# A change to a kernel

A Trainium2 kernel in raw Bass. Each change is traced through the code before it is run; then its result is given, and at the end why.

## The inputs

From the reference program:

~~~python
kernel_name = 'mk_gnn_preln_d1_gnn_r8_af5081'
_drawn_inputs = setup_inputs
def setup_inputs(seed: int=0):
    np.random.seed(seed)
    _w = jnp.asarray
    def _rec_inputs():
        import jax
        import jax.numpy as jnp
        _gk = jax.random.key(seed)
        x = -0.000202 + 1 * jax.random.normal(jax.random.fold_in(_gk, 1), (12500, 128), jnp.float32)
        src = jax.random.randint(jax.random.fold_in(_gk, 2), (200000,), 0, 12500, jnp.int32)
        dst = jax.random.randint(jax.random.fold_in(_gk, 3), (200000,), 0, 12500, jnp.int32)
        _o = jnp.argsort(dst, stable=True)
        src = src[_o]
        dst = dst[_o]
        return (x, src, dst)
    x, src, dst = _rec_inputs()
    def _L0_gnn_setup():
        import jax, jax.numpy as jnp
        import numpy as np
        N, E, F, H, L = (6250, 75000, 128, 128, 5)
        key = jax.random.key(seed)
        ks = jax.random.split(key, 16)
        s = 1.0 / np.sqrt(H)
        u = lambda k, shape: jax.random.uniform(k, shape, jnp.float32, -s, s)
        return {'x': jax.random.normal(ks[0], (N, F), jnp.float32), 'edge_index': jax.random.randint(ks[1], (2, E), 0, N, jnp.int64), 'enc_w1': u(ks[2], (H, F)), 'enc_b1': u(ks[3], (H,)), 'enc_w2': u(ks[4], (H, H)), 'enc_b2': u(ks[5], (H,)), 'conv_w': u(ks[6], (L, H, H)), 'gru_wih': u(ks[7], (3 * H, H)), 'gru_whh': u(ks[8], (3 * H, H)), 'gru_bih': u(ks[9], (3 * H,)), 'gru_bhh': u(ks[10], (3 * H,)), 'dec_w1': u(ks[11], (H, H)), 'dec_b1': u(ks[12], (H,)), 'dec_w2': u(ks[13], (F, H)), 'dec_b2': u(ks[14], (F,))}
    _L0_gnn_all = _L0_gnn_setup()
    _L0_gnn_in = {k: v for k, v in _L0_gnn_all.items() if k in ('enc_w1', 'enc_b1', 'enc_w2', 'enc_b2', 'conv_w', 'gru_wih', 'gru_whh', 'gru_bih', 'gru_bhh', 'dec_w1', 'dec_b1', 'dec_w2', 'dec_b2')}
    del _L0_gnn_all
    return {'x': x, 'src': src, 'dst': dst, 'L0_gnn_enc_w1': _L0_gnn_in['enc_w1'], 'L0_gnn_enc_b1': _L0_gnn_in['enc_b1'], 'L0_gnn_enc_w2': _L0_gnn_in['enc_w2'], 'L0_gnn_enc_b2': _L0_gnn_in['enc_b2'], 'L0_gnn_conv_w': _L0_gnn_in['conv_w'], 'L0_gnn_gru_wih': _L0_gnn_in['gru_wih'], 'L0_gnn_gru_whh': _L0_gnn_in['gru_whh'], 'L0_gnn_gru_bih': _L0_gnn_in['gru_bih'], 'L0_gnn_gru_bhh': _L0_gnn_in['gru_bhh'], 'L0_gnn_dec_w1': _L0_gnn_in['dec_w1'], 'L0_gnn_dec_b1': _L0_gnn_in['dec_b1'], 'L0_gnn_dec_w2': _L0_gnn_in['dec_w2'], 'L0_gnn_dec_b2': _L0_gnn_in['dec_b2']}
def setup_inputs(seed=0):
    import zlib
    import numpy as np
    out = dict(_drawn_inputs(seed))
    spreads = {}
    factors = {'L0_gnn_enc_w1': 3.444,
     'L0_gnn_enc_b1': 5.835,
     'L0_gnn_enc_w2': 3.867,
     'L0_gnn_enc_b2': 9.198,
     'L0_gnn_conv_w': 4.2,
     'L0_gnn_gru_wih': 2.715,
     'L0_gnn_gru_whh': 21.298,
     'L0_gnn_gru_bih': 200.0,
     'L0_gnn_gru_bhh': 200.0,
     'L0_gnn_dec_b1': 8.0,
     'L0_gnn_dec_b2': 4.985}
    for name, (base, spread) in spreads.items():
        noise = np.random.default_rng([zlib.crc32(name.encode()), seed]).standard_normal(out[name].shape)
        drawn = base * np.exp(spread * noise) if base else spread * noise
        out[name] = jnp.asarray(drawn.astype(out[name].dtype))
    for name, factor in factors.items():
        out[name] = (out[name] * factor).astype(out[name].dtype)
    return out
~~~

## The kernel

This version passes the check below. Parts that the changes do not touch are left out, as marked.

~~~python
from contextlib import ExitStack
import concourse.bass as bass
from concourse import mybir
P = 128
F32 = mybir.dt.float32
F32R = mybir.dt.float32r
BF16 = mybir.dt.bfloat16
FP16 = mybir.dt.float16
U8 = mybir.dt.uint8
U16 = mybir.dt.uint16
I16 = mybir.dt.int16
I32 = mybir.dt.int32
ALU = mybir.AluOpType
ACT = mybir.ActivationFunctionType
AX_X = mybir.AxisListType.X
N_NODES = 12500
N_EDGES = 200000
LAYERS = 5
H = 128
EPS = 1e-5
X_PARTS = 4
CHUNK = 512
J = CHUNK // P
CHUNKS = -(-N_NODES // CHUNK)
LAST = CHUNKS - 1
LAST_J = -(-(N_NODES - LAST * CHUNK) // P)
NODES_PAD = LAST * CHUNK + LAST_J * P
BLOCKS = NODES_PAD // P
TILES = -(-N_EDGES // P)
GT = 8
GROUPS = -(-TILES // GT)
GROUP_NODES = NODES_PAD // GROUPS
TILE_NODES = GROUP_NODES // GT
MARGIN = 64
ROWS = P
WINDOW = GROUP_NODES + 2 * MARGIN
PLACE = 2 * H
OLD = WINDOW - GROUP_NODES
STEPS = CHUNK // GROUP_NODES
ITER_TILES = STEPS * GT
TAIL_GROUPS = GROUPS - LAST * STEPS
SLOTS = 4
TILE_COLS = CHUNKS * ITER_TILES
# ... lines 44 to 50 stand in the diff
STRIP_UNITS = PIECES * len(UNITS)
RING_UNITS = 2 * len(UNITS)
PORTIONS = PIECES // 2
PORTION = 2 * PIECE
AHEAD, FRONT, LIGHT = 6, 12, 7
FIRST_BUILT, FIRST_STRIP, FIRST_PORTION = 6, 9, 0
SUB = 4
SUBS = DENSE_CHUNKS * CHUNK // SUB
SET = 4
SET_PAIRS = SET // 2
PAIR_NODES = 2 * SUB
CHUNK_PAIRS = CHUNK // PAIR_NODES
CHUNK_SETS = CHUNK_PAIRS // SET_PAIRS
ALL_PAIRS = DENSE_CHUNKS * CHUNK_PAIRS
SETS = DENSE_CHUNKS * CHUNK_SETS
EIGHTH = 64
EIGHTHS = CHUNK // EIGHTH
HALF = EIGHTH // 2
EIGHTH_PAIRS = EIGHTH // PAIR_NODES
ALL_EIGHTHS = DENSE_CHUNKS * EIGHTHS
ROW = PIECE * EIGHTH
COUNT_BANKS = 3
G_LAST = 7
HOTS = 2
KEYS = BLOCKS * SUB
KEY_SETS = CHUNK // SUB
GRAIN = 16
WIN_ROWS = N_EDGES // GRAIN + 8
FIRST_COLS = -(-TILE_COLS // P)
KEY_BANKS = -(-2 * DENSE_CHUNKS * P // CHUNK)
def cuts(n, parts):
    return [(n * i + parts - 1) // parts for i in range(parts + 1)]
X_AT = cuts(LAST, X_PARTS)
assert GROUP_NODES * GROUPS == NODES_PAD and GROUPS % SLOTS == 0 and STEPS == 2 * SLOTS and TAIL_GROUPS == SLOTS
assert PLACE + WINDOW + ROWS // 2 <= CHUNK
assert MARGIN <= GROUP_NODES and TILE_NODES * GT == GROUP_NODES and FIRST_DENSE < DENSE_CHUNKS
assert PIECE * PIECES == BLOCKS and PIECES % 2 == 0 and KEYS <= CHUNK and KEYS < 2048
assert LAST % (2 * X_PARTS) == 0 and ALL_EIGHTHS % 2 == 0 and SET == 4
W_FOLD, W_HH, W_ENC1, W_ENC2, W_DEC1, W_DEC2 = 0, 3, 7, 8, 10, 11
W_CONV = (9, 6, 12, 13, 14)
W_BLOCKS = 15
W_LATER = 7
B_ENC1, B_ENC2, B_IH, B_HH, B_DEC1 = 0, 1, 2, 5, 8
B_COLS = 9
R, Z, N = 0, 1, 2
DUMP_ROWS = P
G_STEPS = 11
N_LOADS = 4
N_EDGE_LOADS = 4
N_CONSTS = 14
N_FLAGS = 5
def tiles_of(c, s):
    return min(GT, TILES - (c * STEPS + s) * GT) if isinstance(c, int) else GT
def in_turn(a, b):
    n = len(a) + len(b)
    both = [(len(a) and (2 * i + 1) * n / len(a), True, x) for i, x in enumerate(a)]
    both += [(len(b) and (2 * i + 1) * n / len(b), False, x) for i, x in enumerate(b)]
    return [(first, x) for _, first, x in sorted(both)]
def in_stages(*stages, between=None):
    for number in range(CHUNKS + len(stages) - 1):
        for s in reversed(range(len(stages))):
            chunk = number - s
            if stages[s] and 0 <= chunk <= LAST:
                stages[s](chunk, LAST_J if chunk == LAST else J)
        if between:
            between(number)
def wait(engine, semaphore, value):
    if not isinstance(value, int) or value > 0:
        engine.wait_ge(semaphore, value)
class Stage:
    def __init__(self, layer):
        self.layer = layer
        self.first = layer == 0
        self.dense = FIRST_DENSE if self.first else DENSE_CHUNKS
        self.c0 = self.dense
        self.gathered_chunks = LAST - self.dense
        self.steps = GROUPS - self.dense * STEPS
        self.n_pieces = self.dense * PIECES
        self.end = self.steps - LIGHT
        first, end = (self.c0 - 1, STEPS - 1), (LAST, TAIL_GROUPS - 1)
        self.groups = [divmod(g, STEPS) for g in range(first[0] * STEPS + first[1], end[0] * STEPS + end[1] + 1)]
        self.halves = 2 * (end[0] + 1) - (2 * first[0] + first[1] // SLOTS)
        self.staged = end[0] + 1 - first[0]
        self.moves = LAST - self.c0
        self.old_loads = (CHUNKS, 0) if self.first else (self.dense + 1, self.gathered_chunks)
        earlier = [Stage(n) for n in range(layer)]
        self.v = layer * CHUNKS
        self.group = sum(len(e.groups) for e in earlier) - (first[0] * STEPS + first[1])
        self.half = sum(e.halves for e in earlier) - (2 * first[0] + first[1] // SLOTS)
        self.iteration = sum(e.staged for e in earlier) - first[0]
        self.moved = sum(e.moves for e in earlier)
        self.move0 = self.moved - self.c0
        self.strips = sum(e.dense for e in earlier)
        self.old = [sum(e.old_loads[i] for e in earlier) for i in range(2)]
        self.tiles_before = [sum(tiles_of(c, s) for e in earlier for c, s in e.groups if s % SLOTS == slot) for slot in range(SLOTS)]
        self.spread_gru()
    def sets_to(self, step):
        if step < FIRST_BUILT:
            return -(-CHUNK_SETS * (step + 1) // FIRST_BUILT)
        return min(SETS, CHUNK_SETS - (CHUNK_SETS - SETS) * (step + 1 - FIRST_BUILT) // (self.end - FIRST_BUILT))
    def units_to(self, step):
        all_units = self.dense * STRIP_UNITS
        return max(0, min(all_units, -(-all_units * (step + 1 - FIRST_STRIP) // (self.end - FIRST_STRIP))))
    def widened_to(self, step):
        if step < FIRST_STRIP - 1:
            return 0
        return min(self.dense * STRIP_UNITS, self.units_to(step) + len(UNITS))
    def pieces_to(self, step):
        if step >= self.end:
            return self.n_pieces + (0 if self.layer == LAYERS - 1 else min(AHEAD, step + 1 - self.end))
        if self.first:
            return self.units_to(step) // len(UNITS)
        return FRONT - (FRONT - self.n_pieces) * (step + 1) // self.end
    def pieces_at(self, step):
        before = AHEAD if step < 0 else self.pieces_to(step - 1)
        return [divmod(m, PIECES) for m in range(before, self.pieces_to(step))]
    def strip_end(self, i):
        return next(t for t in range(-1, self.steps) if self.pieces_to(t) >= (i + 1) * PIECES)
    def spread_gru(self):
        ready = [(self.strip_end(i) + 2, i) for i in range(self.dense)]
        ready += [((d + 1) * STEPS + (2 if d < self.gathered_chunks - 1 else 1), self.dense + d) for d in range(self.gathered_chunks)]
        self.gru_at, at = {}, -3
        for step, chunk in sorted(ready) + [(self.steps, LAST)]:
            at = self.gru_at[chunk] = max(step, at + 3)
        self.order = sorted(self.gru_at, key=lambda chunk: self.gru_at[chunk])
        for i in range(self.dense - 1):
            assert self.gru_at[i] + 1 <= self.strip_end(i + 1)
        assert self.gru_at[LAST - 1] + 3 == self.gru_at[LAST] == self.steps
    def active(self, step):
        return [(chunk, step - self.gru_at[chunk] + 1) for chunk in self.order if 1 <= step - self.gru_at[chunk] + 1 <= G_LAST]
    def gathered(self, c, s):
        if not isinstance(c, int):
            at = self.c0 + 1
            return c * (2 * 16 * GT) + (self.gathered(at, s) - at * 2 * 16 * GT)
        slot = s % SLOTS
        return 16 * (self.tiles_before[slot] + sum(tiles_of(*g) for g in self.groups if g <= (c, s) and g[1] % SLOTS == slot))
    def number_of(self, chunk):
        return self.order.index(chunk)
    def late_portion(self):
        return (self.dense * J - 1) // PORTION
    def piece(self, i, p):
        if not self.first and isinstance(i, int) and i == 0:
            late = (Stage(self.layer - 1).late_portion(), PORTIONS - 1)
            order = [portion for portion in range(PORTIONS) if portion not in late] + list(late)
            return 2 * order[p // 2] + p % 2
        return p
    def unit(self, i, p, u):
        return (i + self.strips) * STRIP_UNITS + (p * len(UNITS) + u)
    def pieces_loaded(self, i, p):
        return (i + self.strips) * (16 * PIECES // 2) + 16 * (p // 2 + 1)
    def old_loaded(self, d, kind):
        return d * 16 + 16 * (self.old[kind] + 1)
def gnn(nc, x, src, dst, dst_next, firsts, group_firsts, dst_rows, windows, weights, biases, dec_b2, out):
    table = [nc.dram_tensor(f"table{i}", (NODES_PAD, 2 * H), F32, kind="Internal").ap() for i in range(2)]
    folded = nc.dram_tensor("folded", (LAYERS, P, 3 * H), F32, kind="Internal").ap()
    states = nc.dram_tensor("states", (CHUNKS, P, CHUNK), F32, kind="Internal").ap()
    adjacency = nc.dram_tensor("adjacency", (DENSE_CHUNKS, P, PIECES, EIGHTHS * ROW), U8, kind="Internal").ap()
    keys = nc.dram_tensor("keys", (P, 2 * SUBS), F32, kind="Internal").ap()
    sums = nc.dram_tensor("sums", (NODES_PAD + DUMP_ROWS, H), F32, kind="Internal").ap()
    def chunk_rows(rows, c, j):
        if j == J:
            return rows[0:LAST * CHUNK, :].rearrange("(c j p) f -> c p j f", p=P, j=J)[c, :, :, :]
        return rows[LAST * CHUNK:NODES_PAD, :].rearrange("(j p) f -> p j f", p=P)
    def by_tile(tile, j, f=H):
        return tile[:, 0:j * f].rearrange("p (j f) -> p j f", f=f)
    ctx = ExitStack()
    with ctx:
        def sb(name, shape, dt=F32):
            return ctx.enter_context(nc.sbuf_tensor(name, shape, dt))
        def ps(name):
            return ctx.enter_context(nc.psum_tensor(name, [P, CHUNK], F32))
        def sem(name):
            return ctx.enter_context(nc.semaphore(name))
        w = sb("w", [P, W_BLOCKS * H])
        b = sb("b", [P, B_COLS])
        b_rz = sb("b_rz", [P, 2])
        b2_all = sb("b2_all", [P, H])
        ones_all = sb("ones_all", [P, P])
        ones_bf = sb("ones_bf", [P, 1], BF16)
        identity = sb("identity", [P, P])
        src_all = sb("src_all", [P, TILE_COLS], I16)
        dst_rel = sb("dst_rel", [P, TILE_COLS], BF16)
        numbers = sb("numbers", [P, WINDOW], BF16)
        place_cols = sb("place_cols", [P, GROUP_COLS])
        flags = sb("flags", [P, N_FLAGS])
        n_outside = sb("n_outside", [1, 1], I32)
        src_stage = sb("src_stage", [P, ITER_TILES], I32)
        dst_stage = sb("dst_stage", [P, ITER_TILES])
        rows = sb("rows", [P, H])
        place = sb("place", [P, WINDOW])
        running = sb("running", [P, SUM_COLS])
        chunk_sum = sb("chunk_sum", [P, CHUNK])
        strip_sum = sb("strip_sum", [P, CHUNK])
        h_old = [sb("h_old0", [P, CHUNK]), sb("h_old1", [P, CHUNK])]
        gate_r = sb("gate_r", [P, CHUNK])
        gate_z = sb("gate_z", [P, CHUNK])
        gate_n = sb("gate_n", [P, CHUNK])
        diff = sb("diff", [P, CHUNK])
        h_new = sb("h_new", [P, CHUNK])
        pre_n = gate_r
        table_stage = sb("table_stage", [P, J * 2 * H])
        by_half = table_stage[:, :].bitcast(F32R).rearrange("p (j i f) -> p j i f", i=2, f=H)
        first_states = [h_new, chunk_sum]
        relu_h, decT = gate_n, diff
        out_stage = table_stage[:, 0:CHUNK]
        x_stage = table_stage[:, CHUNK:2 * CHUNK]
        x_norm, xT, encT = gate_r, gate_z, gate_n
        early_room = ExitStack()
        room = early_room.enter_context(nc.sbuf_tensor("room", [P, ROOM + HOT_ROOM], F32))
        early_room.close()
        parts = sb("parts", [P, BLOCKS, 2, H], F32R)
        counts = sb("counts", [P, 2, PIECE, CHUNK], F32R)
        raw = sb("raw", [P, 2, EIGHTHS, ROW], U8)
        messages = sb("messages", [P, SLOTS, GT, 2, H], F32R)
        selection = sb("selection", [P, 2, GT, ROWS], F32R)
        taken = [0]
        def carve(elements, dt=F32, size=4):
            at = taken[0]
            taken[0] += (elements * size + 3) // 4
            assert taken[0] <= ROOM
            piece = room[:, at:taken[0]]
            return piece if dt is F32 else piece.bitcast(dt)
        first_room = carve(NODES_PAD + DUMP_ROWS)
        x_rows = first_room[:, 0:NODES_PAD]
        zeros = first_room
        dst_f = carve(TILE_COLS)
        stats = carve(BLOCKS * 6).rearrange("p (k s) -> p k s", s=6)
# ... lines 278 to 420 left out
        parts_loaded = [sem(f"parts_loaded{i}") for i in range(PORTIONS)]
# ... lines 422 to 444 left out
        def choose(engine, general, first_layer, layers):
# ... lines 446 to 448 left out
            with engine.Else():
                first_layer(Stage(0))
                for layer in range(1, LAYERS):
                    layers(Stage(layer))
        @block.sync
        def _(sp):
# ... lines 455 to 457 left out
                a, e = X_AT[i] * J, (X_AT[i + 1] * J if i < X_PARTS - 1 else BLOCKS)
                sp.dma_start(x_rows[:, a * H:e * H].rearrange("p (k f) -> p k f", f=H),
                             x[a * P:e * P, :].rearrange("(k p) f -> p k f", p=P)).then_inc(x_loaded[i], 16)
            def turn(count):
                if not isinstance(count, int):
                    sp.sem_inc(turns[3], 1)
            def store_state(c, j, ready, count):
                sp.wait_ge(ready, count)
                turn(count)
                sp.dma_start(states[c, :, 0:j * P], h_new[:, 0:j * P]).then_inc(state_stored, 16)
            def store_table(t, u, c, j):
                sp.wait_ge(table_out, u + 1)
                turn(u)
                sp.dma_start(chunk_rows(table[t], c, j), by_tile(table_stage, j, 2 * H)).then_inc(table_stored, 16)
            def load_x(n, c, j):
                wait(sp, out_ready, n)
                turn(n)
                sp.dma_start(by_tile(x_stage, j), chunk_rows(x, c, j)).then_inc(x_again, 16)
            def store_out(n, c, j):
                sp.wait_ge(out_ready, n + 1)
                turn(n)
                sp.dma_start(chunk_rows(out, c, j), by_tile(out_stage, j)).then_inc(out_stored, 16)
            sp.wait_ge(fold_out, LAYERS)
            sp.dma_start(folded.rearrange("l p e -> p l e"), fold_stage).then_inc(fold_stored, 16)
            sp.wait_ge(fold_stored, 16)
            def load_fold(layer):
                if layer > 0:
                    sp.wait_ge(gates_ps, 4 * CHUNKS * layer)
                sp.dma_start(w[:, W_FOLD * H:(W_FOLD + 3) * H], folded[layer, :, :]).then_inc(fold_loaded, 16)
            load_fold(0)
            for c in range(CHUNKS):
                j = LAST_J if c == LAST else J
                sp.wait_ge(h0_ready, c + 1)
                sp.dma_start(states[c, :, 0:j * P], first_states[c % 2][:, 0:j * P]).then_inc(first_states_stored[c % 2], 16)
                sp.wait_ge(table_out, c + 1)
                sp.dma_start(chunk_rows(table[0], c, j), by_tile(first_stages[c % 2], j, 2 * H)).then_inc(first_tables_stored[c % 2], 16)
            for u in range(2):
                sp.wait_ge(first_states_stored[u], 16 * ((CHUNKS + 1 - u) // 2))
                sp.wait_ge(first_tables_stored[u], 16 * ((CHUNKS + 1 - u) // 2))
            sp.sem_inc(state_stored, 16 * CHUNKS)
            sp.sem_inc(table_stored, 16 * CHUNKS)
            def load_old(c, j, buffer, last_use):
                if last_use is not None:
                    sp.wait_ge(gru, 5 * last_use + 3)
                    turn(last_use)
                sp.dma_start(h_old[buffer][:, 0:j * P], states[c, :, 0:j * P]).then_inc(h_loaded[buffer], 16)
            def new_state(layer, v, n, c, j):
                if layer < LAYERS - 1:
                    store_state(c, j, gru, 5 * v + 5)
                else:
                    load_x(n, c, j)
            def new_table(layer, v, n, c, j):
                if layer < LAYERS - 1:
                    store_table((layer + 1) % 2, v + CHUNKS, c, j)
                else:
                    store_out(n, c, j)
            def store_eighth(e):
                sp.wait_ge(counts_out, (e + 1) * EIGHTH_PAIRS)
                c, q = divmod(e, EIGHTHS)
                sp.dma_start(adjacency[c, :, :, q * ROW:(q + 1) * ROW], eighth_rows[:, e % 2, :, :]).then_inc(counts_stored[e % 2], 16)
            def load_keys(c):
                wait(sp, hot, (c - 1) * CHUNK_SETS)
                sp.dma_start(chunk_keys[c % 2].rearrange("p (i s) -> p i s", i=2),
                             keys.rearrange("p (i c s) -> c p i s", i=2, s=KEY_SETS)[c, :, :, :]).then_inc(keys_loaded[c % 2], 16)
            def load_piece(k, i, p):
                wait(sp, expanded, (i + k.strips) * STRIP_UNITS + (p - 2) * len(UNITS) + len(UNITS))
                if k.first and p == 0:
                    for u in range(2):
                        sp.wait_ge(counts_stored[u], 16 * (i + 1) * EIGHTHS // 2)
                sp.dma_start(raw[:, p % 2, :, :].rearrange("p q e -> p (q e)"), adjacency[i, :, k.piece(i, p), :]).then_inc(raw_loaded[p % 2], 16)
            def load_portion(layer, portion, stored):
                sp.wait_ge(table_stored, 16 * (CHUNKS * layer + stored + 1))
                a = portion * PORTION
                sp.dma_start(parts[:, a:a + PORTION, :, :].rearrange("p k i f -> p k (i f)").bitcast(F32),
                             table[layer % 2][a * P:(a + PORTION) * P, :].rearrange("(k p) f -> p k f", p=P)).then_inc(parts_loaded[portion], 16)
            def last_chunk_of(portion):
                return min(LAST, ((portion + 1) * PORTION - 1) // J)
            def next_portion(k, portion):
                if k.layer < LAYERS - 1:
                    sp.wait_ge(unit_used, (k.strips + k.dense - 1) * STRIP_UNITS + (portion + 1) * 2 * len(UNITS))
                    stored = max(k.number_of(c) for c in range(portion * PORTION // J, last_chunk_of(portion) + 1))
                    load_portion(k.layer + 1, portion, stored)
            def next_portions(k, step):
                late = k.late_portion()
                for portion in range(PORTIONS - 1):
                    used = (k.dense - 1) * PIECES + 2 * portion + 2
                    if portion != late and k.pieces_to(step - 2) < used <= k.pieces_to(step - 1):
                        next_portion(k, portion)
                if step == k.gru_at[k.dense - 1] + 5:
                    next_portion(k, late)
            def first_layer(k):
                following = Stage(1)
                def load_after(i, p):
                    i, p = divmod(i * PIECES + p + 2, PIECES)
                    if i < k.dense:
                        load_piece(k, i, p)
                    else:
                        load_piece(following, i - k.dense, p)
                sp.wait_ge(state_stored, 16 * CHUNKS)
                sp.wait_ge(keys_out, KEY_BANKS)
                sp.dma_start(keys, edge_keys).then_inc(keys_stored, 16)
                sp.wait_ge(keys_stored, 16)
                load_keys(0)
                load_keys(1)
                sp.wait_ge(key_cols_there, 1)
                load_old(k.order[0], J, 0, None)
                def states_and_tables(step):
                    for chunk, t in k.active(step):
                        n, j = k.order.index(chunk), LAST_J if chunk == LAST else J
                        if t == 4:
                            if n + 1 < CHUNKS:
                                after = k.order[n + 1]
                                load_old(after, LAST_J if after == LAST else J, 0, n)
                            new_state(0, n, None, chunk, j)
                        if t == 5:
                            new_table(0, n, None, chunk, j)
                def after_unit(n):
                    n += len(UNITS)
                    if n < k.dense * STRIP_UNITS and n % len(UNITS) == len(UNITS) - 1:
                        load_after(*divmod(n // len(UNITS), PIECES))
                def after_set(m):
                    done = (m + 1) * SET_PAIRS
                    if done % EIGHTH_PAIRS == 0:
                        store_eighth(done // EIGHTH_PAIRS - 1)
                    if (m + 1) % CHUNK_SETS == 0 and 2 <= (m + 1) // CHUNK_SETS + 1 < DENSE_CHUNKS:
                        load_keys((m + 1) // CHUNK_SETS + 1)
                for step in range(k.steps):
                    work = in_turn(range(k.units_to(step - 1), k.units_to(step)), range(k.sets_to(step - 1), k.sets_to(step)))
                    if not work:
                        states_and_tables(step)
                    for at, (is_unit, n) in enumerate(work):
                        if at == min(2, len(work) - 1):
                            states_and_tables(step)
                        if is_unit:
                            after_unit(n)
                        else:
                            after_set(n)
                    if 0 <= step - FIRST_PORTION < PORTIONS:
                        load_portion(0, step - FIRST_PORTION, LAST)
                    if step == FIRST_STRIP - 1:
                        load_piece(k, 0, 0)
                        load_piece(k, 0, 1)
                        load_after(0, 0)
                    if step >= k.end:
                        for i, p in k.pieces_at(step):
                            load_after(i, p)
                    if step == k.end + 1:
                        sp.wait_ge(built, ALL_PAIRS)
                        sp.dma_start(w[:, W_DEC1 * H:(W_DEC2 + 1) * H], weights[:, W_DEC1 * H:(W_DEC2 + 1) * H]).then_inc(weights_again, 16)
                    next_portions(k, step)
                for step in range(k.steps, k.steps + G_LAST):
                    states_and_tables(step)
                load_fold(1)
                next_portion(k, PORTIONS - 1)
            def layers(k):
                layer, c0 = k.layer, k.c0
                last_layer = layer == LAYERS - 1
                following = None if last_layer else Stage(layer + 1)
                def load_after(i, p):
                    i, p = divmod(i * PIECES + p + 2, PIECES)
                    if i < DENSE_CHUNKS:
                        load_piece(k, i, p)
                    elif following:
                        load_piece(following, i - DENSE_CHUNKS, p)
                def states_and_tables(step):
                    for chunk, t in k.active(step):
                        v, n, j = k.v + k.order.index(chunk), k.order.index(chunk), LAST_J if chunk == LAST else J
                        if t == 4:
                            new_state(layer, v, n, chunk, j)
                            if chunk < DENSE_CHUNKS - 1:
                                load_old(chunk + 1, J, 0, v)
                            if chunk == DENSE_CHUNKS - 1:
                                load_old(LAST, LAST_J, 0, v)
# ... lines 631 to 647 left out
                next_portion(k, PORTIONS - 1)
# ... lines 649 to 747 left out
        def _(act):
# ... lines 749 to 866 left out
            def first_layer(k):
                following = Stage(1)
                def gru_steps(step, *now):
                    for chunk, t in k.active(step):
                        n, j = k.order.index(chunk), LAST_J if chunk == LAST else J
# ... lines 872 to 877 left out
                def unit_after(n):
# ... lines 879 to 882 left out
                    if n < k.dense * STRIP_UNITS:
                        i, m = divmod(n, STRIP_UNITS)
                        expand_unit(k, i, *divmod(m, len(UNITS)))
                for step in range(k.steps):
# ... lines 887 to 901 left out
                    if step >= k.end:
                        for i, p in k.pieces_at(step):
                            expand(following, i - k.dense, p)
                            if p == 0:
                                strip_done(k, k.dense - 1)
                for step in range(k.steps, k.steps + G_LAST):
                    gru_steps(step, 2, 3, 4)
            def layers(k):
                layer = k.layer
                following = None if layer == LAYERS - 1 else Stage(layer + 1)
# ... lines 912 to 918 left out
                def gru_steps(step):
                    active = k.active(step)
                    for chunk, t in active:
                        if t != 3:
                            chunk_step(layer, t, k.v + k.order.index(chunk), k.order.index(chunk), LAST_J if chunk == LAST else J)
                    for chunk, t in active:
                        if t == 3:
                            chunk_step(layer, t, k.v + k.order.index(chunk), k.order.index(chunk), LAST_J if chunk == LAST else J)
# ... lines 927 to 954 left out
        def _(dve):
# ... lines 956 to 1196 left out
            def first_layer(k):
                c0 = k.c0
                def gru_steps(step):
                    for chunk, t in k.active(step):
                        n, j = k.order.index(chunk), LAST_J if chunk == LAST else J
# ... lines 1202 to 1220 left out
                for step in range(k.steps):
# ... lines 1222 to 1233 left out
                    else:
                        add_previous(k, c, s, sum_used=k.order.index(c - 2) if c > c0 + 1 else None)
# ... lines 1236 to 1260 left out
            def layers(k):
                layer, c0 = k.layer, k.c0
                def gru_steps(step):
                    for chunk, t in k.active(step):
                        h = h_old[0 if chunk < DENSE_CHUNKS or chunk == LAST else 1]
                        chunk_step(layer, t, k.v + k.order.index(chunk), k.order.index(chunk), LAST_J if chunk == LAST else J, h)
# ... lines 1267 to 1272 left out
                for step in range(k.steps):
# ... lines 1274 to 1279 left out
                    else:
                        add_previous(k, c, s, sum_used=k.v + k.order.index(c - 2) if c > c0 + 1 else k.v - 1)
# ... lines 1282 to 1341 left out
        def _(pe):
# ... lines 1343 to 1484 left out
            def first_layer(k):
                c0 = k.c0
                following = Stage(1)
                def gru_steps(step, *now):
                    for chunk, t in k.active(step):
                        n, j = k.order.index(chunk), LAST_J if chunk == LAST else J
                        if chunk == LAST:
                            a, complete = running, (agg_added, 2 * (k.group + GROUPS))
                        elif chunk < k.dense:
# ... lines 1494 to 1503 left out
                for step in range(k.steps):
# ... lines 1505 to 1517 left out
                    if step >= k.end:
                        for i, p in k.pieces_at(step):
                            sum_piece(following, i - k.dense, p)
# ... lines 1521 to 1538 left out
            def layers(k):
                layer, c0 = k.layer, k.c0
                last_layer = layer == LAYERS - 1
                following = None if last_layer else Stage(layer + 1)
# ... lines 1543 to 1557 left out
                def gru_steps(step):
                    for chunk, t in k.active(step):
                        n = k.order.index(chunk)
# ... lines 1561 to 1613 left out
BUILD_ROOM = (PORTIONS - 2) * PORTION * 2 * H
# ... lines 1615 to 1658 left out
~~~

## The check

Each version is built for the chip and then run in the instruction-level simulator with its race detector on. The run must end, and the outputs must be finite and agree with the reference within bounds. A version can fail by a data race, a semaphore race, a deadlock, NaN or inf, wrong values, a read of memory that it has not written, or a refusal by the build. The simulator fills memory that was never written with NaN and refuses most reads of bytes that still belong to an earlier tile.

## Change 1, to the kernel above

~~~diff
--- before.py
+++ after.py
@@ -44,7 +44,7 @@
 GROUP_COLS = CHUNKS * STEPS
 SUM_COLS = CHUNK + MARGIN
 DENSE_CHUNKS = 13
-FIRST_DENSE = 10
+FIRST_DENSE = 11
 PIECE = 7
 PIECES = BLOCKS // PIECE
 UNITS = ((0, 4), (4, 7))
~~~

### Trace

1. The diff has one hunk: `FIRST_DENSE` goes from 10 to 11. Through `self.dense = FIRST_DENSE if self.first` it alters Stage(0) only: `dense`, `c0`, `gathered_chunks`, `steps`, `end`, `groups`, `gru_at`, `order`, `late_portion()`. Through the running sums over `earlier` it also alters the offsets of later stages. Touched are `parts` portions, `table[1]`, `raw` pieces, and the counts on `table_stored`, `unit_used`, `expanded` and `gru`.

2. Fixed numbers: CHUNKS = 25, LAST = 24, LAST_J = 2, NODES_PAD = 12544, BLOCKS = 98, GROUPS = 196, STEPS = 8, PIECES = 14, STRIP_UNITS = 28, PORTIONS = 7, PORTION = 14 blocks. The assertion `FIRST_DENSE < DENSE_CHUNKS` reads 11 < 13 and holds. New Stage(0): dense 11, c0 11, gathered_chunks 13, steps 196 - 88 = 108, end 101, n_pieces 154.

3. Do the assertions in `spread_gru` still hold? `units_to(t)` = ceil(308(t-8)/92). A strip ends at the first t with units_to >= 28(i+1), which gives strip_end = 17, 25, 33, 42, 50, 58, 67, 75, 83, 92, 100. Ready times for the dense chunks are these plus 2: 19, 27, 35, 44, 52, 60, 69, 77, 85, 94, 102. Gathered chunks 11 to 22 are ready at 10, 18, ..., 98, and chunk 23 at 105.

4. With `max(step, at + 3)`, the schedule is: 11 at 10, 12 at 18, 0 at 21, 13 at 26, 1 at 29, 14 at 34, 2 at 37, 15 at 42, 3 at 45, 16 at 50, 4 at 53, 17 at 58, 5 at 61, 18 at 66, 6 at 69, 19 at 74, 7 at 77, 20 at 82, 8 at 85, 21 at 90, 9 at 94, 22 at 98, 10 at 102, 23 at 105, 24 at 108. For `gru_at[i] + 1 <= strip_end(i + 1)`: 22 <= 25 first, 62 <= 67 in the middle, 95 <= 100 last; the rest fit too. The last assertion reads 105 + 3 = 108 = steps. The printed build checks accept the value.

5. Is the late portion still loaded? `step == k.gru_at[k.dense - 1] + 5` is 107, inside `range(108)`. `late_portion()` = (44 - 1)//14 = 3, and `piece` for layer 1 places portions in the order 0, 1, 2, 4, 5, 3, 6. So portion 3 is issued, once.

6. Does one late portion cover the last dense chunk? Chunk 10 has blocks 40 to 43. Portion 2 has blocks 28 to 41 and portion 3 has 42 to 55. Chunk 10 straddles both. Before the change, chunk 9 had blocks 36 to 39, wholly in portion 2, which was then the late one. In later layers chunk 12 has blocks 48 to 51, wholly in portion 3. So portion 2 is now treated as early although it needs chunk 10.

7. When is portion 2 issued on SP? `used = (k.dense - 1) * PIECES + 2 * portion + 2` = 140 + 6 = 146. `pieces_to(t)` >= 146 needs 292 units, first at t = 95 (ceil(308*87/92) = 292; t = 94 gives 288). The condition `k.pieces_to(step - 2) < used <= k.pieces_to(step - 1)` is true at step 96.

8. What does it wait for? `stored = max(k.number_of(c) ...)` runs over c = 28//4 = 7 to `last_chunk_of(2)` = 41//4 = 10. Chunk 10 has index 22 in the order of step 4. `load_portion(1, 2, 22)` then waits for `table_stored` >= 16*(25 + 23) = 768.

9. Who supplies 768? The preliminary `sp.sem_inc(table_stored, 16 * CHUNKS)` gives 400. Each `store_table` adds 16 on completion and is issued by SP at t == 5, step gru_at + 4. Through step 96 the stores of chunks with gru_at <= 92 are issued, indices 0 to 19, twenty of them: 400 + 320 = 720. Chunk 10's store belongs to step 106, later in the same SP stream. Every printed increment of `table_stored` in this path comes from SP. SP therefore stands at a wait that only its own later instructions can satisfy. The value 768 can never be reached, whatever the other engines do.

10. Is this path taken? `choose` puts `first_layer(Stage(0))` in the Else branch. The condition is left out, but `dst` is uniform and sorted, so an edge's node wanders by some 14 nodes from its even place against MARGIN 64; the specialised path is the natural one.

11. Could a race precede it? The wait includes chunk 10, so no stale row of `table[1]` is read; the safety of the count is what blocks. Hidden lines on `expand_unit` and room sizes cannot be judged. The certain fault is the stopped SP queue at step 96 of layer 0, ahead of any output. A hang is forecast.

Verdict before the run: it deadlocks (chance of passing: 3 in 100).

### Result

The version deadlocked.

~~~text
DeadlockException: Deadlock detected!
simulate(): machine quiescent with 37 timeline(s) still parked — deadlock:
  core 0 I-10071: parked on SemWait { wait: SyncWait { sync_type: semaphore, id: 175, ant_name: Some("raw_loaded0"), wait_mode: sem_ge_imm, wait_value: Some(1216), wait_reg: None }, receive_overhead_ns: 4 }
  core 0 I-1180: parked on SemWait { wait: SyncWait { sync_type: semaphore, id: 169, ant_name: Some("table_stored"), wait_mode: sem_ge_imm, wait_value: Some(768), wait_reg: None }, receive_overhead_ns: 0 }
  core 0 I-21557: parked on SemWait { wait: SyncWait { sync_type: semaphore, id: 171, ant_name: Some("built"), wait_mode: sem_ge_imm, wait_value: Some(814), wait_reg: None }, receive_overhead_ns: 7 }
[cut]
~~~

## Trying a fix

Steps 6 to 9 found it: `table_stored` is parked at 768, portion 2's wait for chunk 10. This repair defers every portion holding chunk 10 and moves it back in `piece`; deferring only the load, to step 107, would leave layer 1's ahead pieces wanting portion 2 too early.

~~~diff
--- before.py
+++ after.py
@@ -189,7 +189,9 @@
     def late_portion(self):
         return (self.dense * J - 1) // PORTION
+    def late_portions(self):
+        return list(range((self.dense - 1) * J // PORTION, self.late_portion() + 1))
     def piece(self, i, p):
         if not self.first and isinstance(i, int) and i == 0:
-            late = (Stage(self.layer - 1).late_portion(), PORTIONS - 1)
+            late = Stage(self.layer - 1).late_portions() + [PORTIONS - 1]
             order = [portion for portion in range(PORTIONS) if portion not in late] + list(late)
             return 2 * order[p // 2] + p % 2
@@ -539,11 +541,12 @@
                     load_portion(k.layer + 1, portion, stored)
             def next_portions(k, step):
-                late = k.late_portion()
+                late = k.late_portions()
                 for portion in range(PORTIONS - 1):
                     used = (k.dense - 1) * PIECES + 2 * portion + 2
-                    if portion != late and k.pieces_to(step - 2) < used <= k.pieces_to(step - 1):
+                    if portion not in late and k.pieces_to(step - 2) < used <= k.pieces_to(step - 1):
                         next_portion(k, portion)
                 if step == k.gru_at[k.dense - 1] + 5:
-                    next_portion(k, late)
+                    for portion in late:
+                        next_portion(k, portion)
             def first_layer(k):
                 following = Stage(1)
~~~

Portions 2 and 3 are now issued at step 107, after chunk 10's table store at step 106. Layer 1 takes portions 0, 1, 4, 5, 2, 3, 6, so its six ahead pieces need only 0, 1 and 4. Later layers keep portion 3 alone. The risk is left-out code that calls `late_portion()` itself, or a second count that does not follow dense 11. Chance of passing: 78 in 100.

The patched version passed the check.

The run confirms that deferring portions 2 and 3 together lets the eleven-chunk version end with right values; the patched version was not run on a chip. It cures the fault and keeps the change. That layer 1 would want portion 2 too early rests on the left-out wait in `sum_piece`; no run tested the `piece` hunk alone.

## Why change 1 failed

The deciding rule comes from the code: a wait must not stand, on one instruction stream, ahead of an increment that it needs. The Trainium skill's overview gives each engine its own instruction stream, so a chip would hang too (not run). With ten dense chunks, chunk 9 lay wholly in portion 2, the late one, and that protected these lines.

The trace in hindsight. The forecast was right, by the real cause. Steps 6 to 9 decided it, and they hold when recounted: strip ends 17 to 100, the order with chunk 10 at index 22, `pieces_to(94)` = 144 and `pieces_to(95)` = 146, and twenty stores through step 96. Step 10 rested on the left-out condition of `choose` and an estimate of the edge spread; the message fits the first-layer path and settles that doubt. Step 9 spoke for printed increments, and the park shows that no hidden one fills the gap. Step 11 left hidden room sizes open; the patched version passes with the same constants.

To carry over. When a count that sets a boundary between early and late work changes, recompute which portions hold rows of the last chunk. Then compare each wait's value with the increments, from its own queue or another, that can arrive without anything that stands behind the wait.
